# A change to a kernel

A Trainium2 kernel in raw Bass. Each change is traced through the code before it is run; then its result is given, and at the end why.

## The inputs

From the reference program:

~~~python
kernel_name = 'mk_macaron_d2_jaxref_r8_1598c6'
~~~

The reference program's inputs, by name, type and shape:

~~~text
L0_attn_x: float32 [4, 512, 512]
L0_attn_wq: float32 [512, 512]
L0_attn_wk: float32 [512, 128]
L0_attn_wv: float32 [512, 128]
L0_attn_wo: float32 [512, 512]
L0_ffn_w_gate: float32 [1376, 512]
L0_ffn_b_gate: float32 [1376]
L0_ffn_w_up: float32 [1376, 512]
L0_ffn_b_up: float32 [1376]
L0_ffn_w_down: float32 [512, 1376]
L0_ffn_b_down: float32 [512]
L1_attn_wq: float32 [512, 4096]
L1_attn_wk: float32 [512, 1024]
L1_attn_wv: float32 [512, 1024]
L1_attn_wo: float32 [4096, 512]
L1_ffn_qweight: int32 [512, 384]
L1_ffn_weight_scale: float32 [512, 1]
L1_ffn_weight_zero_point: float32 [512, 1]
L1_ffn_bias: float32 [512]
~~~

## The kernel

This version passes the check below. Parts that the changes do not touch are left out, as marked.

~~~python
from contextlib import ExitStack
import numpy as np
import concourse.bass as bass
from concourse import mybir
F32 = mybir.dt.float32
F32R = mybir.dt.float32r
BF16 = mybir.dt.bfloat16
I32 = mybir.dt.int32
ALU = mybir.AluOpType
ACT = mybir.ActivationFunctionType
AX = mybir.AxisListType
ds = bass.ds
P = 128
BATCH, SEQ, D = 4, 512, 512
TOK = BATCH * SEQ
NT = TOK // P
TB = SEQ // P
# ... lines 18 to 27 left out
UH = P // HD0
UKV = UH * KV0 // H0
UNITS0 = H0 // UH * BATCH
QCOL = 2 * UKV * HD0
QKV0_W = C * (QCOL + P)
VWIN = 2 * P - HD0
HD1 = 128
G1, R1 = 8, 4
UNITS1 = G1 * BATCH
PIECES = 2 + 2 * R1
NEG = -1e30
QORDER = (3, 2, 0, 1)
# ... lines 40 to 45 left out
WBANK = (5, 7)
def after(eng, sem, count):
    if not (isinstance(count, int) and count <= 0):
        eng.wait_ge(sem, count)
# ... lines 50 to 57 left out
class Program:
# ... lines 59 to 64 left out
    def place(self):
# ... lines 66 to 105 left out
        with ExitStack() as s:
# ... lines 107 to 112 left out
            with ExitStack() as f:
# ... lines 114 to 124 left out
                self.a_q2 = tensor(f, "a_q2", [P, 2, UH // 2, SEQ], F32R)
                self.a_k2 = tensor(f, "a_k2", [P, 2, 2, UKV, SEQ], F32R)
                self.a_vh = tensor(f, "a_vh", [P, UKV, TB, VWIN], F32R)
                self.a_vl = tensor(f, "a_vl", [P, UKV, TB, VWIN], F32R)
                self.a_oth = tensor(f, "a_oth", [P, SEQ], F32R)
                self.a_otl = tensor(f, "a_otl", [P, SEQ], F32R)
            with ExitStack() as f:
                self.r_raw = tensor(f, "r_raw", [P, 512])
                self.r_wh = tensor(f, "r_wh", [P, PIECES, 512], F32R)
                self.r_wl = tensor(f, "r_wl", [P, PIECES, 512], F32R)
# ... lines 135 to 138 left out
                self.r_qh = tensor(f, "r_qh", [P, 2, SEQ], F32R)
                self.r_ql = tensor(f, "r_ql", [P, 2, SEQ], F32R)
                self.r_kh = tensor(f, "r_kh", [P, 2, SEQ], F32R)
                self.r_kl = tensor(f, "r_kl", [P, 2, SEQ], F32R)
# ... lines 143 to 145 left out
                self.r_oth = tensor(f, "r_oth", [P, R1, SEQ], F32R)
                self.r_otl = tensor(f, "r_otl", [P, R1, SEQ], F32R)
# ... lines 148 to 163 left out
        last = stages[-1]
# ... lines 165 to 206 left out
    def norm_vector(self, dve, s):
# ... lines 208 to 213 left out
        if s.prev is None:
# ... lines 215 to 217 left out
        for b in range(BATCH):
# ... lines 219 to 238 left out
            for j in range(TB):
                m = TB * b + j
                after(dve, nm.turned, m - TB + 1)
# ... lines 242 to 250 left out
    def norm_tensor(self, pe, s):
        nc, nm = self.nc, s.norm
        for m in range(NT):
            pe.wait_ge(nm.normed, m + 1)
            after(pe, nm.lo, m - 3)
# ... lines 256 to 274 left out
class GatedFfn:
# ... lines 276 to 279 left out
        self.pr, self.nc = pr, pr.nc
# ... lines 281 to 305 left out
    def sync(self, sp):
        pr = self.pr
        if self.prev is not None:
# ... lines 309 to 328 left out
    def weights_hi(self, act, i, par, loads):
        act.wait_ge(self.raw[par], loads)
        after(act, self.down, i * 16 - 16)
# ... lines 332 to 334 left out
        pr = self.pr
# ... lines 336 to 338 left out
    def gate_up(self, pe, t, i, s):
        pr, par, b, hp = self.pr, s // 4 % 2, s % 4, s % 2
        if b == 0:
            pe.wait_ge(self.w_lo, i + 1)
        if isinstance(t, int) and t < 4:
            pe.wait_ge(self.norm.lo, TB * (b + 1))
        after(pe, self.h, t - 1)
        tok = slice(SEQ * b, SEQ * b + SEQ)
        for bank, cols in ((2 * hp, self.gate_cols), (2 * hp + 1, self.up_cols)):
# ... lines 348 to 352 left out
    def down_rows(self, pe, t, s):
        pr, par, hp = self.pr, s // 4 % 2, s % 2
        pe.wait_ge(self.h_lo, t + 1)
        if isinstance(t, int) and t == 0:
            pe.wait_ge(self.norm.lo, NT)
        for j in range(TB):
            after(pe, self.x_new, t * 4 + (j - 3))
# ... lines 360 to 380 left out
    def act_step(self, act, t, i, s):
        pr, b, hp = self.pr, s % 4, s % 2
# ... lines 383 to 385 left out
        after(act, self.h, t - 1)
# ... lines 387 to 389 left out
        after(act, self.down, t * 4 - 4)
# ... lines 391 to 408 left out
    def vec_h(self, dve, t, i, s):
        pr, hp = self.pr, s % 2
        dve.wait_ge(self.silu, t + 1)
        after(dve, self.h_lo, t - 1)
# ... lines 413 to 416 left out
        pr, b = self.pr, s % 4
# ... lines 418 to 439 left out
        pr, hp = self.pr, s % 2
# ... lines 441 to 443 left out
    def gpsimd(self, pool):
        nc, pr = self.nc, self.pr
        if self.prev is not None:
# ... lines 447 to 464 left out
class DequantFfn:
# ... lines 466 to 469 left out
        self.pr, self.nc = pr, pr.nc
# ... lines 471 to 485 left out
    def sync(self, sp):
        pr = self.pr
        if self.prev is not None:
# ... lines 489 to 493 left out
    def vector(self, dve):
        nc, pr = self.nc, self.pr
        dve.wait_ge(self.coded, 48)
        if self.prev is not None:
            dve.wait_ge(self.prev.x_new, self.prev.x_new_total)
        for c, (word, shift) in enumerate(((0, 0), (0, 6), (1, 0), (2, 0))):
# ... lines 500 to 521 left out
        nc, pr = self.nc, self.pr
# ... lines 523 to 528 left out
    def tensor(self, pe):
        nc, pr = self.nc, self.pr
        pr.norm_tensor(pe, self)
        pe.wait_ge(self.w_lo, C)
        for m in range(NT):
            pe.wait_ge(self.norm.lo, m + 1)
            after(pe, self.x_new, m - 3)
# ... lines 536 to 541 left out
class Heads:
    NORM_BANK = 3
    def __init__(self, pr, tag):
        self.pr, self.nc = pr, pr.nc
# ... lines 546 to 548 left out
        self.score = sem(f"{tag}_score")
# ... lines 550 to 559 left out
        self.work = sem(f"{tag}_work")
        self.taken = sem(f"{tag}_taken")
# ... lines 562 to 570 stand in the diff
            for a, (qt, kt) in enumerate(products):
                nc.tensor.matmul(pr.ps[:, bank, col:col + SWIDE[q]], qt[:, P * q:P * q + P],
                                 kt[:, 0:SWIDE[q]], start=(a == 0), stop=False)
# ... lines 574 to 580 stand in the diff
                src = POFF[q] + P * k
                last = nc.tensor.transpose(pr.ps[:, TBANK[bank], P * at:P * at + P],
                                           pr.p[:, src:src + P], pr.ident[:])
            last.then_inc(self.turn, 1)
        pe.wait_ge(self.prob, n * 4 + 1)
# ... lines 586 to 591 stand in the diff
        pr, nc = self.pr, self.nc
        pe.wait_ge(self.p_lo, n * 3 + 3)
        for k in range(TB):
            lo = min(k, TB - 2) * P
            for a, v, p in ((0, v_hi, pr.pth), (1, v_lo, pr.pth), (2, v_hi, pr.ptl)):
                last = nc.tensor.matmul(pr.ps[:, OBANK, lo:SEQ], v(k), p[:, k, lo:SEQ],
# ... lines 598 to 608 stand in the diff
    def normalise(self, dve, n):
        pr, nc = self.pr, self.nc
        for i, tiles in enumerate(((3,), (2,), (0, 1))):
            dve.wait_ge(self.exp, n * 4 + (1, 2, 4)[i])
            a, b = tiles[0], tiles[-1] + 1
            nc.vector.reciprocal(pr.rsum[:, a:b], pr.psum_[:, a:b]).then_inc(self.inv, 1)
            dve.wait_ge(self.inv, n * 3 + (i + 1))
            for q in tiles:
                p = pr.p[:, POFF[q]:POFF[q] + P * (q + 1)]
                nc.vector.tensor_scalar(p, p, pr.rsum[:, q:q + 1], None, ALU.mult).then_inc(self.prob, 1)
# ... lines 619 to 625 left out
    def probs_lo(self, dve, n):
        pr = self.pr
        for i in range(3):
            dve.wait_ge(self.p_hi, n * 3 + (i + 1))
# ... lines 630 to 640 stand in the diff
                                 bias=pr.nmax[:, q:q + 1],
                                 accum_out=pr.psum_[:, q:q + 1]).then_inc(self.exp, 1)
    def probs_hi(self, act, n):
        for i in range(3):
            act.wait_ge(self.turn, n * 3 + (i + 1))
            src, hi = self.turned_views(i, self.pr.pth)
            self.nc.scalar.copy(hi, src).then_inc(self.p_hi, 1)
    def clear(self, pool, more):
        pr, nc = self.pr, self.nc
        pool.wait_ge(self.norm.lo, NT)
        regions = [pr.p[:, P:2 * P], pr.pth[:, 3, 2 * P:3 * P].bitcast(F32),
                   pr.ptl[:, 3, 2 * P:3 * P].bitcast(F32)] + more
        for i, r in enumerate(regions):
            after(pool, self.zeroed, i)
# ... lines 655 to 658 left out
class SmallHeads(Heads):
    x_new_total = UNITS0 * 7
    Q_SCALE = HD0 ** -0.5
    COPIES = UH * 4 + UKV * 8
    def __init__(self, pr, tag):
# ... lines 664 to 670 left out
        self.wo_lo = sem(f"{tag}_wo_lo")
        self.q_hi = sem(f"{tag}_q_hi")
# ... lines 673 to 687 stand in the diff
    def project(self, pe, u, w, bank, cols):
        pr = self.pr
        pe.wait_ge(self.norm.lo, NT)
        after(pe, self.taken, w - 1)
        pe.wait_ge(self.qkv_lo, u + 1)
        step = QCOL + P
# ... lines 694 to 698 left out
        last.then_inc(self.work, 1)
    def turn_values(self, pe, u, w, bank, w_kv):
        pr = self.pr
        pe.wait_ge(pr.consts, 5)
        pe.wait_ge(self.taken, w_kv + 1)
        after(pe, self.taken, w - 1)
        for k in range(TB):
            last = self.nc.tensor.transpose(pr.ps[:, bank, P * k:P * k + P], pr.a_vt[:, P * k:P * k + P],
                                            pr.ident[:])
        last.then_inc(self.work, 1)
    def result(self, pe, u, w, bank, j):
        pr = self.pr
        if j == 0:
            pe.wait_ge(self.o_lo, u + 1)
            pe.wait_ge(self.wo_lo, u + 1)
        after(pe, self.taken, w - 1)
        tok = slice(P * j, P * j + P)
        for a, o, wt in ((0, pr.a_oth, pr.a_oh), (1, pr.a_oth, pr.a_ol), (2, pr.a_otl, pr.a_oh)):
            last = self.nc.tensor.matmul(pr.ps[:, bank, :], o[:, tok], wt[:], start=(a == 0), stop=(a == 2))
        last.then_inc(self.work, 1)
    def values(self, pe, n, u, j, vt_item):
        pr = self.pr
        if j == 0:
            pe.wait_ge(self.taken, vt_item + 1)
            after(pe, self.o_lo, u)
        at = VWIN - P - HD0 * j
        kv = j // (UH // UKV)
        last = self.attend(pe, n, lambda k: pr.a_vh[:, kv, k, at:at + P], lambda k: pr.a_vl[:, kv, k, at:at + P],
# ... lines 727 to 771 stand in the diff
        dve.wait_ge(self.q_hi, u + 1)
        self.nc.vector.scalar_tensor_tensor(out=pr.a_ql[:], in0=pr.ps[:, bank, :], scalar=self.Q_SCALE,
                                            in1=pr.a_qh[:].bitcast(F32), op0=ALU.mult,
                                            op1=ALU.subtract).then_inc(self.taken, 1)
    def take_kv(self, dve, u, bank):
        pr, n = self.pr, UKV * HD0
        dve.wait_ge(self.k_hi, u + 1)
        self.nc.vector.tensor_tensor(pr.a_kl[n:2 * n, :], pr.ps[n:2 * n, bank, :],
                                     pr.a_kh[n:2 * n, :].bitcast(F32), ALU.subtract)
        self.nc.vector.tensor_copy(pr.a_vt[:], pr.ps[:, bank, :]).then_inc(self.taken, 1)
    def value_views(self, bank, kv, dst):
        src = self.pr.ps[:, bank, :].rearrange("p (k n) -> p k n", k=TB)
        return src[:, :, HD0 * kv:HD0 * kv + HD0], dst[:, kv, :, VWIN - P:VWIN - P + HD0]
    def take_vt(self, dve, u, bank):
        pr = self.pr
        dve.wait_ge(self.v_hi, u * UKV + UKV)
        for kv in range(UKV):
            src, lo = self.value_views(bank, kv, pr.a_vl)
            _, hi = self.value_views(bank, kv, pr.a_vh)
            ins = self.nc.vector.tensor_tensor(lo, src, hi.bitcast(F32), ALU.subtract)
        ins.then_inc(self.taken, 1)
    def take_out(self, dve, u):
        pr = self.pr
        dve.wait_ge(self.o_hi, u + 1)
        self.nc.vector.tensor_tensor(pr.a_otl[:], pr.ps[:, OBANK, :], pr.a_oth[:].bitcast(F32),
                                     ALU.subtract).then_inc(self.o_lo, 1)
    def take_result(self, dve, u, w, bank, t):
        dve.wait_ge(self.work, w + 1)
        xm = self.x_tile((u & 3) * TB + t)
        self.nc.vector.tensor_tensor(xm, self.pr.ps[:, bank, :], xm,
                                     ALU.add).then_inc(self.taken, 1)
# ... lines 803 to 851 stand in the diff
        for kv in range(UKV):
            src, hi = self.value_views(bank, kv, self.pr.a_vh)
            self.nc.scalar.copy(hi, src).then_inc(self.v_hi, 1)
    def hi_out(self, act, u):
        act.wait_ge(self.out, u + 1)
        self.nc.scalar.copy(self.pr.a_oth[:], self.pr.ps[:, OBANK, :]).then_inc(self.o_hi, 1)
# ... lines 858 to 883 stand in the diff
            self.unit_scalar(act, k * 2, 0)
# ... lines 885 to 891 stand in the diff
        self.nc.gpsimd.tensor_tensor(pr.a_wl[:], pr.a_rawqkv[:], pr.a_wh[:].bitcast(F32),
                                     ALU.subtract).then_inc(self.qkv_lo, 1)
    def lo_wo(self, pool, u):
        pr = self.pr
# ... lines 896 to 898 left out
    def gpsimd(self, pool):
        pr = self.pr
        self.lo_qkv(pool, 0)
        half = P // 2
        self.clear(pool, [pr.a_vh[:].bitcast(F32), pr.a_vl[:].bitcast(F32),
                          pr.a_k2[half:P, 0, 0].bitcast(F32), pr.a_k2[half:P, 1, 0].bitcast(F32),
                          pr.a_k2[0:half, 0, 1].bitcast(F32), pr.a_k2[0:half, 1, 1].bitcast(F32)])
# ... lines 906 to 917 stand in the diff
        pr = self.pr
        sp.wait_ge(self.taken, w + 1)
        for h in range(UH):
            for r in range(4):
                at = P // 2 * (h % 2) + HD0 * r
                part = (pr.a_qh, pr.a_ql)[r % 2]
                sp.dma_start(pr.a_q2[at:at + HD0, par, h // 2, :].bitcast(F32),
                             part[HD0 * h:HD0 * h + HD0, :].bitcast(F32)).then_inc(self.spread, 16)
    def spread_k(self, sp, w, par):
        pr = self.pr
        sp.wait_ge(self.taken, w + 1)
        for kv in range(UKV):
            for half in range(2):
                for r in range(4):
                    at = P // 2 * half + HD0 * r
                    src = UKV * HD0 + HD0 * kv
                    part = (pr.a_kh, pr.a_kl)[r // 2]
                    sp.dma_start(pr.a_k2[at:at + HD0, par, half, kv, :].bitcast(F32),
                                 part[src:src + HD0, :].bitcast(F32)).then_inc(self.spread, 16)
    def chunk_sync(self, sp, c, last=False):
        pr = self.pr
        for b in range(BATCH):
            u = c * BATCH + b
            if not (last and b + 2 >= BATCH):
                sp.wait_ge(self.qkv_lo, u + 2)
# ... lines 943 to 953 stand in the diff
            sp.wait_ge(self.prev.x_new, self.prev.x_new_total)
        sp.dma_start(pr.a_rawqkv[:], pr.io["at0_qkv"][0:P, :]).then_inc(self.qkv_in, 16)
        sp.dma_start(pr.a_rawo[:], pr.io["at0_o"][0:P, :]).then_inc(self.wo_in, 16)
# ... lines 957 to 964 stand in the diff
        self.chunk_sync(sp, C - 1, last=True)
class RopeHeads(Heads):
    x_new_total = UNITS1 * 11
    def __init__(self, pr, tag):
# ... lines 969 to 975 left out
        self.sine = sem(f"{tag}_sine")
        self.turned = sem(f"{tag}_turned")
# ... lines 978 to 999 stand in the diff
        after(pe, self.taken, w - 1)
        tok = slice(SEQ * batch, SEQ * batch + SEQ)
# ... lines 1002 to 1005 left out
        last.then_inc(self.work, 1)
    def turn_values(self, pe, w, bank, w_v):
        pr = self.pr
        pe.wait_ge(self.taken, w_v + 1)
        after(pe, self.taken, w - 1)
        for k in range(TB):
            last = self.nc.tensor.transpose(pr.ps[:, bank, P * k:P * k + P], pr.r_vt[:, P * k:P * k + P],
                                            pr.ident[:])
        last.then_inc(self.work, 1)
    def results(self, pe, u, need, items):
        pr = self.pr
        pe.wait_ge(self.o_lo, u * R1 + R1)
        pe.wait_ge(self.w_lo, need)
        for t, (w, bank) in enumerate(items):
            after(pe, self.taken, w - 1)
            tok = slice(P * t, P * t + P)
            for h in range(R1):
                o = PIECES - R1 + h
                for a, x, wt in ((0, pr.r_oth, pr.r_wh), (1, pr.r_oth, pr.r_wl), (2, pr.r_otl, pr.r_wh)):
                    last = self.nc.tensor.matmul(pr.ps[:, bank, :], x[:, h, tok], wt[:, o, :],
                                                 start=(h == 0 and a == 0), stop=(h == R1 - 1 and a == 2))
            last.then_inc(self.work, 1)
    def output(self, pe, n):
        pr = self.pr
# ... lines 1030 to 1078 stand in the diff
    def rotate(self, dve, r, bank):
        pr, nc = self.pr, self.nc
        dve.wait_ge(self.swap, r + 1)
        after(dve, self.t_lo, r)
        nc.vector.tensor_tensor(pr.r_t[:], pr.ps[:, bank, :], pr.r_cos[:], ALU.mult).then_inc(self.taken, 1)
        nc.vector.tensor_tensor(pr.r_sw[:], pr.r_sw[:], pr.r_sin[:], ALU.mult).then_inc(self.sine, 1)
    def take_v(self, dve, w, bank):
        dve.wait_ge(self.work, w + 1)
        self.nc.vector.tensor_copy(self.pr.r_vt[:], self.pr.ps[:, bank, :]).then_inc(self.taken, 1)
    def take_vt(self, dve, u, bank):
        pr = self.pr
        dve.wait_ge(self.v_hi, u + 1)
        self.nc.vector.tensor_tensor(pr.r_vl[:], pr.ps[:, bank, :].rearrange("p (k d) -> p k d", k=TB),
                                     pr.r_vh[:].bitcast(F32), ALU.subtract).then_inc(self.taken, 1)
    def take_out(self, dve, n, j):
        pr = self.pr
        dve.wait_ge(self.o_hi, n + 1)
        self.nc.vector.tensor_tensor(pr.r_otl[:, j, :], pr.ps[:, OBANK, :], pr.r_oth[:, j, :].bitcast(F32),
                                     ALU.subtract).then_inc(self.o_lo, 1)
    def take_result(self, dve, m, w, bank):
        dve.wait_ge(self.work, w + 1)
        xm = self.pr.x[:, m, :]
        self.nc.vector.tensor_tensor(xm, self.pr.ps[:, bank, :], xm, ALU.add).then_inc(self.taken, 1)
    def group_vector(self, dve, g, first=False, last=False):
        for b in range(BATCH):
            u, par = g * BATCH + b, b % 2
# ... lines 1105 to 1128 stand in the diff
        self.rotate(dve, 0, WBANK[self.AHEAD["k"] % 2])
# ... lines 1130 to 1140 stand in the diff
    def split(self, act, p, slot):
        act.wait_ge(self.w_in, p * 16 + 16)
        self.nc.scalar.copy(self.pr.r_wh[:, slot, :], self.pr.r_raw[:]).then_inc(self.w_hi, 1)
    def swap_halves(self, act, r, w, bank):
        pr, half = self.pr, P // 2
        act.wait_ge(self.work, w + 1)
        after(act, self.turned, r)
        self.nc.scalar.copy(pr.r_sw[0:half, :], pr.ps[half:P, bank, :])
        self.nc.scalar.copy(pr.r_sw[half:P, :], pr.ps[0:half, bank, :]).then_inc(self.swap, 1)
    def turned_hi(self, act, r, part):
        act.wait_ge(self.turned, r + 1)
        self.nc.scalar.copy(part, self.pr.r_t[:]).then_inc(self.t_hi, 1)
    def hi_vt(self, act, w, bank):
        pr = self.pr
        act.wait_ge(self.work, w + 1)
        self.nc.scalar.copy(pr.r_vh[:], pr.ps[:, bank, :].rearrange("p (k d) -> p k d", k=TB)
                            ).then_inc(self.v_hi, 1)
# ... lines 1158 to 1164 stand in the diff
            u, par = g * BATCH + b, b % 2
# ... lines 1166 to 1189 stand in the diff
    def scalar(self, act):
        pr = self.pr
# ... lines 1192 to 1195 left out
            self.split(act, piece, piece)
        for r, (kind, part) in enumerate((("k", pr.r_kh), ("q0", pr.r_qh), ("q1", pr.r_qh))):
# ... lines 1198 to 1210 stand in the diff
        self.nc.gpsimd.tensor_tensor(pr.r_wl[:, slot, :], pr.r_raw[:], pr.r_wh[:, slot, :].bitcast(F32),
                                     ALU.subtract).then_inc(self.w_lo, 1)
    def rotated(self, pool, r, hi, lo):
        pr = self.pr
        pool.wait_ge(self.sine, r + 1)
        self.nc.gpsimd.tensor_tensor(pr.r_t[:], pr.r_t[:], pr.r_sw[:], ALU.add).then_inc(self.turned, 1)
        pool.wait_ge(self.t_hi, r + 1)
        self.nc.gpsimd.tensor_tensor(lo, pr.r_t[:], hi.bitcast(F32), ALU.subtract).then_inc(self.t_lo, 1)
    def group_gpsimd(self, pool, g, last=False):
        pr = self.pr
        for b in range(BATCH):
            u, par = g * BATCH + b, b % 2
# ... lines 1223 to 1231 stand in the diff
                    self.split_lo(pool, g * PIECES + piece, piece % PIECES)
    def gpsimd(self, pool):
        pr = self.pr
# ... lines 1235 to 1240 left out
        self.rotated(pool, 0, pr.r_kh[:, 0, :], pr.r_kl[:, 0, :])
        for r, s in ((1, 0), (2, 1)):
            self.rotated(pool, r, pr.r_qh[:, s, :], pr.r_ql[:, s, :])
# ... lines 1244 to 1249 left out
    def load_piece(self, sp, p, rows):
        pr = self.pr
        after(sp, self.w_lo, p)
        sp.dma_start(pr.r_raw[:], pr.io["at1_w"][ds(rows, P), :]).then_inc(self.w_in, 16)
    def sync(self, sp):
        pr = self.pr
        if self.prev is not None:
# ... lines 1257 to 1260 left out
        for p in range(1, 6 + PIECES):
            self.load_piece(sp, p, p * P)
        with sp.Fori(1, G1 - 1) as g:
            for k in range(6, 6 + PIECES):
                self.load_piece(sp, g * PIECES + k, g * (PIECES * P) + k * P)
        for k in range(6, PIECES):
            p = (G1 - 1) * PIECES + k
# ... lines 1268 to 1281 left out
def kernel(**inputs):
# ... lines 1283 to 1287 left out
    io = {k: nc.dram_tensor(f"in_{k}", v.shape, mybir.dt.from_np(v.dtype), kind="ExternalInput").ap()
          for k, v in arrays.items()}
    io["out"] = nc.dram_tensor("out", (TOK, D), F32, kind="ExternalOutput").ap()
# ... lines 1291 to 1293 left out
def layout(a):
# ... lines 1295 to 1315 left out
    o = a["L1_attn_wo"].reshape(G1, R1, P, D)
    q = q.reshape(G1, R1, P, C * HD1)
    out["at1_w"] = np.concatenate([k[:, None], v[:, None], q, o], 1).reshape(G1 * PIECES * P, C * HD1)
# ... lines 1319 to 1322 left out
~~~

## The check

Each version is built for the chip and then run in the instruction-level simulator with its race detector on. The run must end, and the outputs must be finite and agree with the reference within bounds. A version can fail by a data race, a semaphore race, a deadlock, NaN or inf, wrong values, a read of memory that it has not written, or a refusal by the build. The simulator fills memory that was never written with NaN and refuses most reads of bytes that still belong to an earlier tile.

## Change 1, to the kernel above

~~~diff
--- before.py
+++ after.py
@@ -562,9 +562,9 @@
         self.x_new = self.taken
     def tile_ready(self, m):
         return self.x_new_total
-    def scores(self, pe, n, products):
+    def scores(self, pe, n, products, tiles=QORDER):
         pr, nc = self.pr, self.nc
-        for i, q in enumerate(QORDER):
+        for q in tiles:
             bank, col = SBANK[q]
             if q == 0:
                 after(pe, self.p_lo, n * 3)
@@ -574,7 +574,7 @@
             own = col + P * q
             nc.tensor.matmul(pr.ps[:, bank, own:own + P], pr.identb[:], pr.maskb[:], start=False,
                              stop=True).then_inc(self.score, 1)
-    def turn_probs(self, pe, n):
+    def turn_probs(self, pe, n, between=None):
         pr, nc = self.pr, self.nc
         def turn(bank, blocks):
             for at, q, k in blocks:
@@ -586,6 +586,8 @@
         turn("A", [(k, 3, k) for k in range(4)])
         pe.wait_ge(self.prob, n * 4 + 2)
         turn("B", [(k, 2, k) for k in range(3)])
+        if between is not None:
+            between()
         pe.wait_ge(self.prob, n * 4 + 4)
         turn("C", [(2 * k + q, q, k) for k in range(2) for q in range(2)])
     def attend(self, pe, n, v_hi, v_lo, first, end):
@@ -598,11 +600,11 @@
                                         start=(first and k == 0 and a == 0),
                                         stop=(end and k == TB - 1 and a == 2))
         return last
-    def maxima(self, dve, n):
+    def maxima(self, dve, n, tiles=QORDER):
         pr, nc = self.pr, self.nc
-        for i, q in enumerate(QORDER):
-            if i < 3:
-                dve.wait_ge(self.score, n * 4 + (i + 1 if i < 2 else 4))
+        for q in tiles:
+            if q != 1:
+                dve.wait_ge(self.score, n * 4 + {3: 1, 2: 2, 0: 4}[q])
             bank, col = SBANK[q]
             nc.vector.tensor_reduce(pr.nmax[:, q:q + 1], pr.ps[:, bank, col:col + P * (q + 1)], AX.X,
                                     ALU.max, negate=True).then_inc(self.max, 1)
@@ -630,11 +632,11 @@
             src, lo = self.turned_views(i, pr.ptl)
             _, hi = self.turned_views(i, pr.pth)
             self.nc.vector.tensor_tensor(lo, src, hi.bitcast(F32), ALU.subtract).then_inc(self.p_lo, 1)
-    def exponentials(self, act, n):
+    def exponentials(self, act, n, tiles=QORDER):
         pr, nc = self.pr, self.nc
-        for i, q in enumerate(QORDER):
-            if i < 3:
-                act.wait_ge(self.max, n * 4 + (i + 1 if i < 2 else 4))
+        for q in tiles:
+            if q != 1:
+                act.wait_ge(self.max, n * 4 + {3: 1, 2: 2, 0: 4}[q])
             bank, col = SBANK[q]
             w = P * (q + 1)
             nc.scalar.activation(pr.p[:, POFF[q]:POFF[q] + w], pr.ps[:, bank, col:col + w], ACT.Exp,
@@ -673,15 +675,18 @@
         self.k_hi = sem(f"{tag}_k_hi")
         self.v_hi = sem(f"{tag}_v_hi")
         self.spread = sem(f"{tag}_spread")
-    @staticmethod
-    def item(u, kind, j=0):
+    AHEAD = {"kv": 0, "q": 1, "vt": 2}
+    ORDER = {"kv": 0, "q": 1, "y": 2, "vt": 6}
+    ORDER_LAST = {"y": 0, "end": 4}
+    def item(self, u, kind, j=0):
         if isinstance(u, int) and u == 0:
-            return 2 + {"vt": 0, "q": 1, "kv": 2}[kind]
-        return u * 7 + (-2 + {"vt": 0, "y": 1 + j, "q": 5, "kv": 6}[kind])
-    def bank(self, ps_, kind, j=0):
-        if kind == "first":
-            return WBANK[j]
-        return WBANK[(ps_ * 7 + {"vt": 0, "y": 1 + j, "q": 5, "kv": 6}[kind]) % 2]
+            return 3 + self.AHEAD[kind]
+        order = self.ORDER_LAST if isinstance(u, int) and u == UNITS0 - 1 else self.ORDER
+        return u * 7 + (order[kind] + j - 1)
+    def bank(self, u, par, kind, j=0):
+        if isinstance(u, int):
+            return WBANK[self.item(u, kind, j) % 2]
+        return WBANK[(par * 7 + self.ORDER[kind] + j - 1) % 2]
     def x_of(self, u, part, c):
         col = (u & 3) * SEQ
         return part[:, c, ds(col, SEQ)]
@@ -727,45 +732,49 @@
                            first=(j == 0), end=(j == UH - 1))
         if j == UH - 1:
             last.then_inc(self.out, 1)
+    def products(self, par, j):
+        pr = self.pr
+        return [(pr.a_q2[:, par, j // 2, :], pr.a_k2[:, par, j % 2, j // (UH // UKV), :])]
     def unit_tensor(self, pe, u, par, first=False, last=False):
-        pr = self.pr
         for j in range(UH):
             n = u * UH + j
-            if j == 0:
-                pe.wait_ge(self.spread, u * (16 * self.COPIES) + 16 * self.COPIES)
-            self.scores(pe, n, [(pr.a_q2[:, par, j // 2, :], pr.a_k2[:, par, j % 2, j // (UH // UKV), :])])
-            if j == 1 and not first:
-                for t in range(TB):
-                    self.result(pe, u - 1, self.item(u, "y", t), self.bank(par, "y", t), t)
-            if j == 2 and not last:
-                self.project(pe, u + 1, self.item(u, "q"), self.bank(par, "q"), QCOL)
-            if j == 3 and not last:
-                self.project(pe, u + 1, self.item(u, "kv"), self.bank(par, "kv"), 0)
-            if j > 0:
-                self.values(pe, n - 1, u, j - 1, self.item(u, "vt"))
-            elif not first:
-                self.values(pe, n - 1, u - 1, UH - 1, None)
-            if j == 0:
-                kv = 1 if first else self.item(u - 1, "kv")
-                self.turn_values(pe, u, self.item(u, "vt"), self.bank(par, "vt"), kv)
-            self.turn_probs(pe, n)
+            more = not (last and j == UH - 1)
+            following = self.products(par, j + 1) if j + 1 < UH else self.products(1 - par, 0)
+            def large_scores():
+                if j == UH - 1:
+                    pe.wait_ge(self.spread, u * (16 * self.COPIES) + 2 * 16 * self.COPIES)
+                self.scores(pe, n + 1, following, QORDER[:2])
+            self.turn_probs(pe, n, large_scores if more else None)
+            if j == 0 and not last:
+                self.project(pe, u + 1, self.item(u, "kv"), self.bank(u, par, "kv"), 0)
+            if j == 1 and not last:
+                self.project(pe, u + 1, self.item(u, "q"), self.bank(u, par, "q"), QCOL)
+            if 1 <= j <= TB and not first:
+                self.result(pe, u - 1, self.item(u, "y", j - 1), self.bank(u, par, "y", j - 1), j - 1)
+            if more:
+                self.scores(pe, n + 1, following, QORDER[2:])
+            self.values(pe, n, u, j, self.AHEAD["vt"] if first else self.item(u - 1, "vt"))
+            if j == UH - 1 and not last:
+                self.turn_values(pe, u, self.item(u, "vt"), self.bank(u, par, "vt"), self.item(u, "kv"))
     def tensor(self, pe):
         self.pr.norm_tensor(pe, self)
         pe.wait_ge(self.norm.lo, NT)
-        self.project(pe, 0, 0, WBANK[0], QCOL)
-        self.project(pe, 0, 1, WBANK[1], 0)
+        self.project(pe, 0, self.AHEAD["kv"], WBANK[0], 0)
+        self.project(pe, 0, self.AHEAD["q"], WBANK[1], QCOL)
+        self.turn_values(pe, 0, self.AHEAD["vt"], WBANK[0], self.AHEAD["kv"])
         pe.wait_ge(self.zeroed, self.n_zero)
+        pe.wait_ge(self.spread, 16 * self.COPIES)
+        self.scores(pe, 0, self.products(0, 0))
         self.unit_tensor(pe, 0, 0, first=True)
         self.unit_tensor(pe, 1, 1)
         with pe.Fori(1, UNITS0 // 2 - 1) as k:
             self.unit_tensor(pe, k * 2, 0)
             self.unit_tensor(pe, k * 2 + 1, 1)
         self.unit_tensor(pe, UNITS0 - 2, 0)
-        self.unit_tensor(pe, UNITS0 - 1, 1, last=True)
-        self.values(pe, UNITS0 * UH - 1, UNITS0 - 1, UH - 1, None)
+        u = UNITS0 - 1
+        self.unit_tensor(pe, u, 1, last=True)
         for t in range(TB):
-            w = self.item(UNITS0 - 1, "q") + t
-            self.result(pe, UNITS0 - 1, w, WBANK[w % 2], t)
+            self.result(pe, u, self.item(u, "end", t), self.bank(u, 1, "end", t), t)
     n_zero = 9
     def take_q(self, dve, u, bank):
         pr = self.pr
@@ -803,49 +812,56 @@
     def unit_vector(self, dve, u, par, first=False, last=False):
         for j in range(UH):
             n = u * UH + j
-            self.maxima(dve, n)
-            self.normalise(dve, n)
-            if j == 1 and not first:
-                for t in range(TB):
-                    self.take_result(dve, u - 1, self.item(u, "y", t), self.bank(par, "y", t), t)
-            if j == 2 and not last:
-                self.take_q(dve, u + 1, self.bank(par, "q"))
-            if j == 3 and not last:
-                self.take_kv(dve, u + 1, self.bank(par, "kv"))
-            if j == 0:
-                if not first:
-                    self.take_out(dve, u - 1)
-                self.take_vt(dve, u, self.bank(par, "vt"))
+            more = not (last and j == UH - 1)
+            if more:
+                self.maxima(dve, n + 1, QORDER[:2])
             self.probs_lo(dve, n)
+            if j == 0 and not last:
+                self.take_kv(dve, u + 1, self.bank(u, par, "kv"))
+            if j == 1 and not last:
+                self.take_q(dve, u + 1, self.bank(u, par, "q"))
+            if 1 <= j <= TB and not first:
+                self.take_result(dve, u - 1, self.item(u, "y", j - 1), self.bank(u, par, "y", j - 1), j - 1)
+            if more:
+                self.maxima(dve, n + 1, QORDER[2:])
+                self.normalise(dve, n + 1)
+            if j == UH - 1:
+                self.take_out(dve, u)
+                if not last:
+                    self.take_vt(dve, u + 1, self.bank(u, par, "vt"))
     def vector(self, dve):
         self.pr.norm_vector(dve, self)
-        self.take_q(dve, 0, WBANK[0])
-        self.take_kv(dve, 0, WBANK[1])
+        self.take_kv(dve, 0, WBANK[0])
+        self.take_q(dve, 0, WBANK[1])
+        self.take_vt(dve, 0, WBANK[0])
+        self.maxima(dve, 0)
+        self.normalise(dve, 0)
         self.unit_vector(dve, 0, 0, first=True)
         self.unit_vector(dve, 1, 1)
         with dve.Fori(1, UNITS0 // 2 - 1) as k:
             self.unit_vector(dve, k * 2, 0)
             self.unit_vector(dve, k * 2 + 1, 1)
         self.unit_vector(dve, UNITS0 - 2, 0)
-        self.unit_vector(dve, UNITS0 - 1, 1, last=True)
-        self.take_out(dve, UNITS0 - 1)
+        u = UNITS0 - 1
+        self.unit_vector(dve, u, 1, last=True)
         for t in range(TB):
-            w = self.item(UNITS0 - 1, "q") + t
-            self.take_result(dve, UNITS0 - 1, w, WBANK[w % 2], t)
+            self.take_result(dve, u, self.item(u, "end", t), self.bank(u, 1, "end", t), t)
     def split_qkv(self, act, u):
         act.wait_ge(self.qkv_in, u * 16 + 16)
         self.nc.scalar.copy(self.pr.a_wh[:], self.pr.a_rawqkv[:]).then_inc(self.qkv_hi, 1)
-    def split_wo(self, act, u):
+    def split_wo(self, act, u, last_use):
+        if last_use is not None:
+            act.wait_ge(self.work, last_use + 1)
         act.wait_ge(self.wo_in, u * 16 + 16)
         self.nc.scalar.copy(self.pr.a_oh[:], self.pr.a_rawo[:]).then_inc(self.wo_hi, 1)
     def hi_q(self, act, u, w, bank):
         act.wait_ge(self.work, w + 1)
-        after(act, self.spread, u * (16 * self.COPIES))
         self.nc.scalar.activation(self.pr.a_qh[:], self.pr.ps[:, bank, :], ACT.Copy,
                                   scale=self.Q_SCALE).then_inc(self.q_hi, 1)
     def hi_kv(self, act, u, w, bank):
         n = UKV * HD0
         act.wait_ge(self.work, w + 1)
+        after(act, self.spread, u * (16 * self.COPIES))
         self.nc.scalar.copy(self.pr.a_kh[n:2 * n, :], self.pr.ps[n:2 * n, bank, :]).then_inc(self.k_hi, 1)
     def hi_vt(self, act, w, bank):
         act.wait_ge(self.work, w + 1)
@@ -858,26 +874,32 @@
     def unit_scalar(self, act, u, par, first=False, last=False, last2=False):
         for j in range(UH):
             n = u * UH + j
-            self.exponentials(act, n)
-            if j == 2 and not last:
-                self.hi_q(act, u + 1, self.item(u, "q"), self.bank(par, "q"))
-            if j == 3 and not last:
-                self.hi_kv(act, u + 1, self.item(u, "kv"), self.bank(par, "kv"))
-            if j == 0:
-                if not first:
-                    self.hi_out(act, u - 1)
-                self.hi_vt(act, self.item(u, "vt"), self.bank(par, "vt"))
+            more = not (last and j == UH - 1)
             self.probs_hi(act, n)
-            if j == 2:
-                self.split_wo(act, u)
+            if more:
+                self.exponentials(act, n + 1, QORDER[:2])
+            if j == 0 and not last:
+                self.hi_kv(act, u + 1, self.item(u, "kv"), self.bank(u, par, "kv"))
+            if j == 1 and not last:
+                self.hi_q(act, u + 1, self.item(u, "q"), self.bank(u, par, "q"))
+            if more:
+                self.exponentials(act, n + 1, QORDER[2:])
+            if j == UH - 1:
+                self.hi_out(act, u)
+                if not last:
+                    self.hi_vt(act, self.item(u, "vt"), self.bank(u, par, "vt"))
             if j == 4 and not (last or last2):
                 self.split_qkv(act, u + 2)
+            if j == 5:
+                self.split_wo(act, u, None if first else self.item(u, "y", TB - 1))
     def scalar(self, act):
         self.split_qkv(act, 0)
         self.pr.norm_scalar(act, self)
-        self.hi_q(act, 0, 0, WBANK[0])
-        self.hi_kv(act, 0, 1, WBANK[1])
+        self.hi_kv(act, 0, self.AHEAD["kv"], WBANK[0])
+        self.hi_q(act, 0, self.AHEAD["q"], WBANK[1])
+        self.hi_vt(act, self.AHEAD["vt"], WBANK[0])
         self.split_qkv(act, 1)
+        self.exponentials(act, 0)
         self.unit_scalar(act, 0, 0, first=True)
         self.unit_scalar(act, 1, 1)
         with act.Fori(1, UNITS0 // 2 - 1) as k:
@@ -885,7 +907,6 @@
             self.unit_scalar(act, k * 2 + 1, 1)
         self.unit_scalar(act, UNITS0 - 2, 0, last2=True)
         self.unit_scalar(act, UNITS0 - 1, 1, last=True)
-        self.hi_out(act, UNITS0 - 1)
     def lo_qkv(self, pool, u):
         pr = self.pr
         pool.wait_ge(self.qkv_hi, u + 1)
@@ -906,12 +927,12 @@
         assert self.cleared == self.n_zero
         self.lo_qkv(pool, 1)
         for u in range(2):
+            self.lo_qkv(pool, u + 2)
             self.lo_wo(pool, u)
-            self.lo_qkv(pool, u + 2)
         with pool.Fori(1, UNITS0 // 2 - 1) as k:
             for s in range(2):
+                self.lo_qkv(pool, k * 2 + (s + 2))
                 self.lo_wo(pool, k * 2 + s)
-                self.lo_qkv(pool, k * 2 + (s + 2))
         for u in (UNITS0 - 2, UNITS0 - 1):
             self.lo_wo(pool, u)
     def spread_q(self, sp, w, par):
@@ -943,11 +964,11 @@
                 rows = c * P + (P if b + 2 >= BATCH else 0)
                 sp.dma_start(pr.a_rawqkv[:], pr.io["at0_qkv"][ds(rows, P), :]).then_inc(self.qkv_in, 16)
             if not (last and b + 1 >= BATCH):
+                self.spread_k(sp, self.item(u, "kv"), 1 - b % 2)
+                self.spread_q(sp, self.item(u, "q"), 1 - b % 2)
                 sp.wait_ge(self.wo_lo, u + 1)
                 rows = c * P + (P if b + 1 >= BATCH else 0)
                 sp.dma_start(pr.a_rawo[:], pr.io["at0_o"][ds(rows, P), :]).then_inc(self.wo_in, 16)
-                self.spread_q(sp, self.item(u, "q"), 1 - b % 2)
-                self.spread_k(sp, self.item(u, "kv"), 1 - b % 2)
     def sync(self, sp):
         pr = self.pr
         if self.prev is not None:
@@ -957,8 +978,8 @@
         sp.wait_ge(self.qkv_lo, 1)
         sp.dma_start(pr.a_rawqkv[:], pr.io["at0_qkv"][0:P, :]).then_inc(self.qkv_in, 16)
         sp.wait_ge(self.zeroed, self.n_zero)
-        self.spread_q(sp, 0, 0)
-        self.spread_k(sp, 1, 0)
+        self.spread_k(sp, self.AHEAD["kv"], 0)
+        self.spread_q(sp, self.AHEAD["q"], 0)
         self.chunk_sync(sp, 0)
         with sp.Fori(1, C - 1) as c:
             self.chunk_sync(sp, c)
@@ -978,22 +999,20 @@
         self.t_hi = sem(f"{tag}_t_hi")
         self.t_lo = sem(f"{tag}_t_lo")
         self.v_hi = sem(f"{tag}_v_hi")
-    AHEAD = {"k": 0, "v": 1, "q0": 2, "q1": 3}
-    ORDER = {"q0": 0, "k": 1, "vt": 2, "q1": 3, "y": 4, "q2": 8, "v": 9, "q3": 10}
-    ORDER_FIRST = {"q0": 0, "k": 1, "vt": 2, "q1": 3, "q2": 4, "v": 5, "q3": 6}
-    ORDER_LAST = {"q0": 0, "vt": 1, "q1": 2, "y": 3, "end": 7}
+    AHEAD = {"k": 0, "v": 1, "q0": 2, "q1": 3, "vt": 4}
+    ORDER_FIRST = {"q0": 0, "q1": 1, "k": 2, "q2": 3, "v": 4, "q3": 5, "vt": 6}
+    ORDER = {"q0": 0, "y": 1, "q1": 5, "k": 6, "q2": 7, "v": 8, "q3": 9, "vt": 10, "end": 6}
     def item(self, u, kind, j=0):
         if isinstance(u, int) and u == 0:
             return len(self.AHEAD) + self.ORDER_FIRST[kind]
-        order = self.ORDER_LAST if isinstance(u, int) and u == UNITS1 - 1 else self.ORDER
-        return u * 11 + (order[kind] + j)
+        return u * 11 + (self.ORDER[kind] + j + 1)
     def bank(self, u, par, kind, j=0):
         if isinstance(u, int):
             return WBANK[self.item(u, kind, j) % 2]
-        return WBANK[(par * 11 + self.ORDER[kind] + j) % 2]
+        return WBANK[(par * 11 + self.ORDER[kind] + j + 1) % 2]
     @staticmethod
     def rotation(u, kind):
-        return u * 5 + (3 + {"q0": 0, "k": 1, "q1": 2, "q2": 3, "q3": 4}[kind])
+        return u * 5 + (3 + {"q0": 0, "q1": 1, "k": 2, "q2": 3, "q3": 4}[kind])
     def project(self, pe, w, bank, piece, need, batch):
         pr = self.pr
         pe.wait_ge(self.w_lo, need)
@@ -1030,49 +1049,55 @@
         after(pe, self.o_lo, n)
         self.attend(pe, n, lambda k: pr.r_vh[:, k, :], lambda k: pr.r_vl[:, k, :],
                     first=True, end=True).then_inc(self.out, 1)
+    def head_scores(self, pe, u, par, j):
+        pr = self.pr
+        pe.wait_ge(self.t_lo, u * 5 + (2 + j))
+        self.scores(pe, u * R1 + j, [(pr.r_qh[:, j % 2, :], pr.r_kh[:, par, :]),
+                                     (pr.r_qh[:, j % 2, :], pr.r_kl[:, par, :]),
+                                     (pr.r_ql[:, j % 2, :], pr.r_kh[:, par, :])])
     def group_tensor(self, pe, g, first=False, last=False):
-        pr = self.pr
         for b in range(BATCH):
             u, par = g * BATCH + b, b % 2
             u_first, u_last = first and b == 0, last and b == BATCH - 1
             nb, ng = (b + 1) % BATCH, g + (b + 1) // BATCH
             for j in range(R1):
                 n = u * R1 + j
-                pe.wait_ge(self.t_lo, u * 5 + (2, 3, 4, 5 if u_last else 6)[j])
-                self.scores(pe, n, [(pr.r_qh[:, j % 2, :], pr.r_kh[:, par, :]),
-                                    (pr.r_qh[:, j % 2, :], pr.r_kl[:, par, :]),
-                                    (pr.r_ql[:, j % 2, :], pr.r_kh[:, par, :])])
-                q = (j + 2) % R1
+                self.turn_probs(pe, n)
                 if not (u_last and j >= 2):
+                    q = (j + 2) % R1
                     self.project(pe, self.item(u, f"q{j}"), self.bank(u, par, f"q{j}"), 2 + q,
                                  (g if j < 2 else ng) * PIECES + (3 + q), b if j < 2 else nb)
-                if j == 0 and not u_last:
-                    self.project(pe, self.item(u, "k"), self.bank(u, par, "k"), 0, ng * PIECES + 1, nb)
-                if j == 1 and not u_first:
+                if j < R1 - 1:
+                    self.head_scores(pe, u, par, j + 1)
+                elif not u_last:
+                    self.head_scores(pe, u + 1, 1 - par, 0)
+                if j == 0:
+                    vt = self.AHEAD["vt"] if u_first else self.item(u - 1, "vt")
+                    pe.wait_ge(self.taken, vt + 1)
+                self.output(pe, n)
+                if j == 0 and not u_first:
                     self.results(pe, u - 1, (g if b == 0 else g + 1) * PIECES,
                                  [(self.item(u, "y", t), self.bank(u, par, "y", t)) for t in range(TB)])
+                if j == 1 and not u_last:
+                    self.project(pe, self.item(u, "k"), self.bank(u, par, "k"), 0, ng * PIECES + 1, nb)
                 if j == 2 and not u_last:
                     self.project(pe, self.item(u, "v"), self.bank(u, par, "v"), 1, ng * PIECES + 2, nb)
-                if j == 1:
-                    pe.wait_ge(self.taken, self.item(u, "vt") + 1)
-                if not (u_first and j == 0):
-                    self.output(pe, n - 1)
-                if j == 0:
-                    self.turn_values(pe, self.item(u, "vt"), self.bank(u, par, "vt"),
-                                     self.AHEAD["v"] if u_first else self.item(u - 1, "v"))
-                self.turn_probs(pe, n)
+                if j == 3 and not u_last:
+                    self.turn_values(pe, self.item(u, "vt"), self.bank(u, par, "vt"), self.item(u, "v"))
     def tensor(self, pe):
         self.pr.norm_tensor(pe, self)
         pe.wait_ge(self.norm.lo, NT)
         for kind, piece in (("k", 0), ("v", 1), ("q0", 2), ("q1", 3)):
             w = self.AHEAD[kind]
             self.project(pe, w, WBANK[w % 2], piece, piece + 1, 0)
+        w = self.AHEAD["vt"]
+        self.turn_values(pe, w, WBANK[w % 2], self.AHEAD["v"])
         pe.wait_ge(self.zeroed, self.n_zero)
+        self.head_scores(pe, 0, 0, 0)
         self.group_tensor(pe, 0, first=True)
         with pe.Fori(1, G1 - 1) as g:
             self.group_tensor(pe, g)
         self.group_tensor(pe, G1 - 1, last=True)
-        self.output(pe, UNITS1 * R1 - 1)
         u = UNITS1 - 1
         self.results(pe, u, G1 * PIECES, [(self.item(u, "end", t), self.bank(u, 1, "end", t)) for t in range(TB)])
     n_zero = 3
@@ -1105,24 +1130,23 @@
             u_first, u_last = first and b == 0, last and b == BATCH - 1
             for j in range(R1):
                 n = u * R1 + j
-                self.maxima(dve, n)
-                self.normalise(dve, n)
+                self.probs_lo(dve, n)
                 if not (u_last and j >= 2):
-                    self.rotate(dve, self.rotation(u, f"q{j}") - (1 if u_last and j else 0),
-                                self.bank(u, par, f"q{j}"))
-                if j == 0 and not u_last:
-                    self.rotate(dve, self.rotation(u, "k"), self.bank(u, par, "k"))
-                if j == 1 and not u_first:
+                    self.rotate(dve, self.rotation(u, f"q{j}"), self.bank(u, par, f"q{j}"))
+                if not (u_last and j == R1 - 1):
+                    self.maxima(dve, n + 1)
+                    self.normalise(dve, n + 1)
+                if j == 0 and not u_first:
                     for t in range(TB):
                         self.take_result(dve, TB * ((b - 1) % BATCH) + t, self.item(u, "y", t),
                                          self.bank(u, par, "y", t))
+                self.take_out(dve, n, j)
+                if j == 1 and not u_last:
+                    self.rotate(dve, self.rotation(u, "k"), self.bank(u, par, "k"))
                 if j == 2 and not u_last:
                     self.take_v(dve, self.item(u, "v"), self.bank(u, par, "v"))
-                if not (u_first and j == 0):
-                    self.take_out(dve, n - 1, (j - 1) % R1)
-                if j == 0:
-                    self.take_vt(dve, u, self.bank(u, par, "vt"))
-                self.probs_lo(dve, n)
+                if j == 3 and not u_last:
+                    self.take_vt(dve, u + 1, self.bank(u, par, "vt"))
     def vector(self, dve):
         self.pr.norm_vector(dve, self)
         dve.wait_ge(self.tables_in, 2 * 16)
@@ -1130,11 +1154,13 @@
         self.take_v(dve, self.AHEAD["v"], WBANK[self.AHEAD["v"] % 2])
         self.rotate(dve, 1, WBANK[self.AHEAD["q0"] % 2])
         self.rotate(dve, 2, WBANK[self.AHEAD["q1"] % 2])
+        self.take_vt(dve, 0, WBANK[self.AHEAD["vt"] % 2])
+        self.maxima(dve, 0)
+        self.normalise(dve, 0)
         self.group_vector(dve, 0, first=True)
         with dve.Fori(1, G1 - 1) as g:
             self.group_vector(dve, g)
         self.group_vector(dve, G1 - 1, last=True)
-        self.take_out(dve, UNITS1 * R1 - 1, R1 - 1)
         u = UNITS1 - 1
         for t in range(TB):
             self.take_result(dve, TB * (BATCH - 1) + t, self.item(u, "end", t), self.bank(u, 1, "end", t))
@@ -1158,7 +1184,7 @@
     def hi_out(self, act, n, j):
         act.wait_ge(self.out, n + 1)
         self.nc.scalar.copy(self.pr.r_oth[:, j, :], self.pr.ps[:, OBANK, :]).then_inc(self.o_hi, 1)
-    SPLITS = {1: 6, 2: 7, 3: 8, 4: 9, 9: 10, 11: 11, 12: 12, 13: 13, 14: 14, 15: 15}
+    SPLITS = {0: 6, 1: 7, 2: 8, 3: 9, 9: 10, 11: 11, 12: 12, 13: 13, 14: 14, 15: 15}
     def group_scalar(self, act, g, first=False, last=False):
         pr = self.pr
         for b in range(BATCH):
@@ -1166,24 +1192,24 @@
             u_first, u_last = first and b == 0, last and b == BATCH - 1
             for j in range(R1):
                 n = u * R1 + j
-                self.exponentials(act, n)
+                self.probs_hi(act, n)
+                if j == 2 and not u_last:
+                    self.turned_hi(act, self.rotation(u, "k"), pr.r_kh[:, 1 - par, :])
                 more = not (u_last and j >= 2)
                 if more:
-                    r = self.rotation(u, f"q{j}") - (1 if u_last and j else 0)
+                    r = self.rotation(u, f"q{j}")
                     self.swap_halves(act, r, self.item(u, f"q{j}"), self.bank(u, par, f"q{j}"))
-                if j == 0:
-                    self.turned_hi(act, r, pr.r_qh[:, 0, :])
-                if j == 0 and not u_last:
+                if not (u_last and j == R1 - 1):
+                    self.exponentials(act, n + 1)
+                if more:
+                    self.turned_hi(act, r, pr.r_qh[:, j % 2, :])
+                if j == 0 and not u_first:
+                    act.wait_ge(self.work, self.item(u, "y", TB - 1) + 1)
+                self.hi_out(act, n, j)
+                if j == 1 and not u_last:
                     self.swap_halves(act, self.rotation(u, "k"), self.item(u, "k"), self.bank(u, par, "k"))
-                if not (u_first and j == 0):
-                    self.hi_out(act, n - 1, (j - 1) % R1)
-                if j == 0:
+                if j == 3 and not u_last:
                     self.hi_vt(act, self.item(u, "vt"), self.bank(u, par, "vt"))
-                self.probs_hi(act, n)
-                if j == 0 and not u_last:
-                    self.turned_hi(act, self.rotation(u, "k"), pr.r_kh[:, 1 - par, :])
-                if j > 0 and more:
-                    self.turned_hi(act, r, pr.r_qh[:, j % 2, :])
                 piece = self.SPLITS.get(R1 * b + j)
                 if piece is not None and not (last and piece >= PIECES):
                     self.split(act, g * PIECES + piece, piece % PIECES)
@@ -1198,13 +1224,14 @@
             w = self.AHEAD[kind]
             self.swap_halves(act, r, w, WBANK[w % 2])
             self.turned_hi(act, r, part[:, 1 if kind == "q1" else 0, :])
+        self.hi_vt(act, self.AHEAD["vt"], WBANK[self.AHEAD["vt"] % 2])
         for piece in range(4, 6):
             self.split(act, piece, piece)
+        self.exponentials(act, 0)
         self.group_scalar(act, 0, first=True)
         with act.Fori(1, G1 - 1) as g:
             self.group_scalar(act, g)
         self.group_scalar(act, G1 - 1, last=True)
-        self.hi_out(act, UNITS1 * R1 - 1, R1 - 1)
     def split_lo(self, pool, p, slot):
         pr = self.pr
         pool.wait_ge(self.w_hi, p + 1)
@@ -1223,9 +1250,8 @@
             u_last = last and b == BATCH - 1
             for j in range(R1):
                 if not (u_last and j >= 2):
-                    self.rotated(pool, self.rotation(u, f"q{j}") - (1 if u_last and j else 0),
-                                 pr.r_qh[:, j % 2, :], pr.r_ql[:, j % 2, :])
-                if j == 0 and not u_last:
+                    self.rotated(pool, self.rotation(u, f"q{j}"), pr.r_qh[:, j % 2, :], pr.r_ql[:, j % 2, :])
+                if j == 1 and not u_last:
                     self.rotated(pool, self.rotation(u, "k"), pr.r_kh[:, 1 - par, :], pr.r_kl[:, 1 - par, :])
                 piece = self.SPLITS.get(R1 * b + j)
                 if piece is not None and not (last and piece >= PIECES):
~~~

### Trace

**1. Hunks in order.**
- `scores`, `maxima`, `exponentials` take a tile subset. They touch the SBANK banks and `score`, `max`, `exp`.
- `turn_probs` gets a `between` callback ahead of turn "C".
- `SmallHeads.item/bank/AHEAD/ORDER`: items renumbered, banks 5 and 7.
- `SmallHeads.unit_tensor` and `tensor`: scores run one head ahead, and `turn_values` for unit 0 moves into the prologue.
- `unit_vector`, `vector`, `unit_scalar`, `scalar`: reordered to match. The `spread` wait moves from `hi_q` to `hi_kv`, and `split_wo` gains a `work` wait.
- `gpsimd` and `chunk_sync`: `lo_qkv` goes before `lo_wo`; spreads go before the `wo_lo` wait, K before Q.
- `RopeHeads`: the same software pipelining, with new item and rotation orders, SPLITS, prologue and tail.

**2. Tile waits.** The old index waits were 3→1, 2→2, 0→4, with none for 1. The new map `{3: 1, 2: 2, 0: 4}[q]` gives the same numbers, so the counts are unchanged.

**3. Can scores of head n+1 overwrite scores of head n still being read?** The large tiles 3 and 2 are issued after `pe.wait_ge(self.prob, n * 4 + 2)`. `prob` for tile 2 comes from `normalise`, after `exp` of tile 2 and its maxima. Tiles 0 and 1 come later, behind `prob` n*4+4 and `after(pe, self.p_lo, n * 3)` taken at n+1. The transposed banks A, B and C of head n are all read by then. The bank constants are in left-out lines, but every old ordering these tiles had on `p_lo` is kept.

**4. `p`, `pth`, `psum_`.** `exponentials(n+1)` writes `p` on ScalarE after `probs_hi(n)`, which waited for `turn` n*3+3, so the transposes have read `p`. `psum_` and `rsum` were used by `normalise(n)` before `prob` n*4+4, which precedes that turn. `pth` for n is rewritten after turns issued behind `values(n-1)`, and the Trainium skill's TensorE page has matmuls complete in program order. These are ordered.

**5. SmallHeads items.** Prologue: kv 0, q 1, vt 2. Unit 0: kv 3, q 4, vt 5. Unit 1: 7−1 = 6 for kv, q 7, y 8 to 11, vt 12. Unit 2 starts at 13. With U = UNITS0, the last unit u = U−1 has y at 7u−1 to 7u+2 and end at 7u+3 to 7u+6, so the total is 7U, equal to `x_new_total`. TensorE and VectorE both follow this order: j=0 kv, j=1 q and y0, j=2..4 y1..y3, final j vt. Register parity `par * 7 + order - 1` agrees.

**6. `spread`.** `hi_kv` of unit u+1 waits for (u+1)*16*COPIES, and `hi_q` follows it on the same queue, so `a_qh` is still protected by a wait already passed. TensorE waits (u+2)*16*COPIES before head 0 of unit u+1. `a_q2` and `a_k2` of the other parity are rewritten only after `taken` for kv of unit u, issued after unit u−1's last scores. That holds.

**7. Output weights.** `split_wo(u)` at j=5 waits for `work` of y3, issued at j=4, so `a_oh` and `a_ol` have been read. Pool's order, `lo_qkv(u+2)` then `lo_wo(u)`, matches ScalarE's j=4 then j=5. SP now issues spreads before waiting for `wo_lo`, so the later split does not block the next unit's scores. No cycle appears here.

**8. The SmallHeads prologue: does `turn_values` ahead of the `zeroed` wait matter?** The new TensorE order is:

`self.turn_values(pe, 0, self.AHEAD["vt"], WBANK[0], self.AHEAD["kv"])`
`pe.wait_ge(self.zeroed, self.n_zero)`

Pool runs `lo_qkv(0)`, then `clear`, which waits for `norm.lo` NT and clears three regions, then `pr.a_vh[:]`, `pr.a_vl[:]` and four `a_k2` regions: 9 in all. `a_vh` is fourth and `a_vl` fifth, chained by `after(pool, self.zeroed, i)`.

The other writers of `a_vh` and `a_vl` are now these:
- ScalarE `hi_vt(act, 2, bank 5)` waits only `work` ≥ 3, then copies into `dst[:, kv, :, VWIN - P:VWIN - P + HD0]` of `a_vh`.
- VectorE `take_vt(0)` waits only `v_hi` ≥ UKV, then writes the same columns of `a_vl`.

These columns lie inside the whole-tensor clears, so the bytes overlap.

**9. Does anything behind `work` ≥ 3 carry `zeroed`?** The third increment comes from `turn_values`, which waits `consts` 5, `taken` 1 and `after(pe, self.taken, 1)`. `taken` 1 comes from `take_kv(0)`, which waits `k_hi` 1. That comes from `hi_kv(0)`, which waits `work` 1 and a zero `spread` count, skipped by `after`. `work` 1 comes from `project`, which waits `norm.lo` NT and `qkv_lo` 1. Pool raises `qkv_lo` 1 in `lo_qkv(0)`, before `clear`. `consts` is a program-wide semaphore whose increments are not printed; nothing printed ties it to this stage's clear.

SP's `sp.wait_ge(self.zeroed, self.n_zero)` reaches TensorE only through the `spread` wait, also after `turn_values`. ScalarE's `hi_q` and VectorE's `take_q` add no `zeroed` wait. So no chain orders the clears with `hi_vt(0)` or `take_vt(0)`.

Before the change, unit 0's `turn_values` stood inside `unit_tensor`, after `pe.wait_ge(self.zeroed, ...)`, so `work` carried that order. The Trainium skill says engines are parallel and synchronise only through semaphores. Two engines therefore write the same SBUF bytes unordered, and a late clear would also erase unit 0's values.

**10. RopeHeads.** Prologue items are 0 to 4; unit 0 takes 5 to 11 in the order q0, q1, k, q2, v, q3, vt; unit 1 starts at 12. With U = UNITS1, the last end item is 11U−1, giving `x_new_total`. Its `turn_values` also moves above `zeroed`, but `n_zero = 3` covers only `p`, `pth` and `ptl`, not `r_vh` or `r_vl`. Writes to `p` wait for head 0's scores, behind `zeroed`. The hazard of step 9 does not recur there.

**11. Weighing.** The one fault found is the missing order between Pool's clears of `a_vh`/`a_vl` and the first value split. It exists on every schedule as an absent happens-before, so the race detector should report it in the SmallHeads prologue. Wrong values would be only a later consequence, dependent on timing. The forecast is a data race.

Verdict before the run: it fails with a data race (chance of passing: 5 in 100).

### Result

The version failed with a data race.

~~~text
RaceCondition: Single-core race (core 0)
WRITE(a_vh) without proper synchronization with prior op WRITE(a_vh) which is Pool instruction #88, but this WRITE is only synchronized with Pool instructions through #84.
Prior Instruction I-1169 :  PL Memset wait:S[at_zeroed]>=3 out=[dt.float32@a_vh_set:[[1920, 128], [1, 1920]]] mode=Const constant=0  update:S[at_zeroed]++1
Current Instruction I-2089 : ACT TensorCopy wait:S[at_work]>=3 out=[dt.float32r@a_vh_set+112:[[1920, 128], [240, 4], [1, 16]]] in=[dt.float32@ps_set+2560:[[4096, 128], [128, 4], [1, 16]]]  update:S[at_v_hi]++1
~~~

## Trying a fix

Step 9 found this fault. Pool's #88 is the `zeroed` >= 3 Memset of `a_vh`; ScalarE's I-2089, waiting only `at_work` >= 3, carries Pool order through #84. Prologue `turn_values` needs `zeroed` 9 before it, which also orders `take_vt(0)` on `a_vl`.

~~~diff
--- before.py
+++ after.py
@@ -762,6 +762,6 @@
         self.project(pe, 0, self.AHEAD["kv"], WBANK[0], 0)
         self.project(pe, 0, self.AHEAD["q"], WBANK[1], QCOL)
+        pe.wait_ge(self.zeroed, self.n_zero)
         self.turn_values(pe, 0, self.AHEAD["vt"], WBANK[0], self.AHEAD["kv"])
-        pe.wait_ge(self.zeroed, self.n_zero)
         pe.wait_ge(self.spread, 16 * self.COPIES)
         self.scores(pe, 0, self.products(0, 0))
~~~

The third `work` increment now follows all nine clears, so `hi_vt` and, through `v_hi`, `take_vt` inherit their order. `clear` waits only for `norm.lo` and its own chain after `lo_qkv(0)`, so no cycle arises, and no item or semaphore count changes. RopeHeads clears neither `r_vh` nor `r_vl`. The remaining risk is a second fault in the large reordering that this early stop hid, above all in bank use that rests on left-out constants. Chance of passing: 86 in 100.

The patched version passed the check.

The pass confirms that `turn_values` behind `zeroed` 9 orders the clears before both first splits, and shows no second fault that the check detects; the patched version was not run on a chip. The patch cures the fault. It also holds unit 0's transposes, and the value splits behind them, until all nine clears are done, though only the clears of `a_vh` and `a_vl` touch what the splits write. A wait on ScalarE for `zeroed` >= 5 before the prologue's `hi_vt` would cover those two clears, leave the transposes free of them, and reach `take_vt` through `v_hi`; no run tested it.

## Why change 1 failed

The deciding rule is a skill page's, the Trainium skill's overview: engines run in parallel and synchronise only through semaphores. Before the change, `turn_values` for unit 0 stood inside `unit_tensor`, behind TensorE's wait for all nine clears, so its `work` increment carried their order. By the rule a chip is exposed as well, since a late memset would wipe unit 0's values. Not run on a chip.

The trace in hindsight. Steps 8 and 9 decided it: same columns, same missing `zeroed` order, same pair as the message. The `a_vl` pair in step 8 is a second instance, which the message does not name; the patched version orders it too, through `v_hi`. Step 3 rested on the unprinted SBANK layout, and step 9 left the `consts` increments open. The message settles the latter, as no wait brought ScalarE's copy Pool order beyond #84. The passing run shows no fault that the check detects in the reorderings of steps 2 to 7 and 10, including the moved RopeHeads `turn_values`.

To carry over. When a software-pipelining change hoists a producer into a prologue, check whether it crossed a wait for one-time clears, and whether its consumers on other engines got their order against those clears only through its semaphore.
